# A change to a kernel

A Trainium2 kernel in raw Bass. Each change is traced through the code before it is run; then its result is given, and at the end why.

## The inputs

From the reference program:

~~~python
kernel_name = 'mk_xattn_ffn_d1_seqx_r8_371e19'
~~~

The reference program's inputs, by name, type and shape:

~~~text
x: float32 [32, 64, 128]
ctx_1024: float32 [32, 64, 128]
L0_xattn_Wq: float32 [128, 128]
L0_xattn_bq: float32 [128]
L0_xattn_Wk: float32 [128, 128]
L0_xattn_bk: float32 [128]
L0_xattn_Wv: float32 [128, 128]
L0_xattn_bv: float32 [128]
L0_ffn_gate_w: float32 [128, 8]
L0_ffn_gate_b: float32 [8]
L0_ffn_w1: float32 [8, 128, 1024]
L0_ffn_b1: float32 [8, 1024]
L0_ffn_w2: float32 [8, 512, 128]
L0_ffn_b2: float32 [8, 128]
~~~

## The kernel

This version passes the check below. Parts that the changes do not touch are left out, as marked.

~~~python
from contextlib import ExitStack
import numpy as np
import concourse.bass as bass
from concourse import mybir
F32 = mybir.dt.float32
F32R = mybir.dt.float32r
BF16 = mybir.dt.bfloat16
I32 = mybir.dt.int32
ALU = mybir.AluOpType
ACT = mybir.ActivationFunctionType
AX = mybir.AxisListType.X
P = 128
BATCH, SEQ, D = 32, 64, 128
TOK = BATCH * SEQ
NT = TOK // P
G = NT // 2
SLOTS = SEQ // 2
E = 8
FF = 512
FC = FF // P
CH = 2
XT = 256
MAX_TILES = (CH * TOK - E) // XT + E
HALVES = XT // P
AHEAD = 3
NCOL = HALVES * (MAX_TILES + AHEAD)
HOT_STARTS = (0, NT // 4, NT // 2, NT - NT // 4, NT - NT // 8)
HOT_PARTS = tuple(zip(HOT_STARTS, HOT_STARTS[1:] + (NT,)))
QUAD = D // 4
TURNS = (range(0, 4), range(4, 8), range(8, 12), range(12, 14), range(14, NT))
NEG = -3.0e38
LN_EPS = 1e-5
BACK = ((0, 3), (3, 8), (8, 13), (13, NT))
LOGISTIC_R, LOGISTIC_N = 3.9, 10
_W = [("ident", 128), ("fwd", 2 * 128), ("alt", 2 * 2), ("wave", 1), ("dc", 3 * 128),
      ("inv", 2 * 3 * 128), ("tri", 128), ("ones", 128), ("iota", 128), ("pcol", CH),
      ("rev", E), ("steps", E), ("reset", E * NT), ("dummy", NCOL)]
COL, _at = {}, 0
for _name, _n in _W:
    COL[_name] = (_at, _at + _n)
    _at += _n
NCONST = _at
NFIRST = COL["inv"][0]
FROM_RE = {(0, 0, 0): (0, 1), (0, 0, 1): (2, 1), (1, 0, 0): (2, -1), (1, 0, 1): (0, 1),
           (0, 1, 0): (1, 1), (0, 1, 1): (3, 1), (1, 1, 0): (3, 1), (1, 1, 1): (1, -1)}
FROM_IM = {(0, 0, 0): (1, -1), (0, 0, 1): (3, -1), (1, 0, 0): (3, -1), (1, 0, 1): (1, 1),
           (0, 1, 0): (0, 1), (0, 1, 1): (2, 1), (1, 1, 0): (2, -1), (1, 1, 1): (0, 1)}
def constants():
    sig = lambda v: 1.0 / (1.0 + np.exp(-v))
    decay, base = 0.1, 0.5
    dop, ser, nor = ((1 - decay) * base + decay * sig(v) for v in (0.7, 0.8, 0.6))
    mem_scale = 0.4 * dop + 0.3 * ser + 0.3 * nor
    c = np.zeros((P, NCONST), np.float64)
    def put(name, v):
        c[:, COL[name][0]:COL[name][1]] = np.asarray(v, np.float64).reshape(P, -1)
    s, k = np.arange(SEQ), np.arange(SLOTS)
# ... lines 57 to 81 left out
    put("wave", np.tile(1.0 + 0.1 * wave, 2))
# ... lines 83 to 85 left out
    put("iota", np.tile(np.arange(P), (P, 1)))
    put("pcol", np.arange(P)[:, None] + P * np.arange(CH)[None, :])
    put("rev", np.tile(E - np.arange(E), (P, 1)))
    put("steps", np.tile(XT * np.arange(E), (P, 1)))
    reset = np.ones((P, E, NT))
    reset[:, :, 0] = 0
    put("reset", reset)
# ... lines 93 to 102 left out
class Steps:
    def __init__(self, eng, sem):
        self.eng, self.sem, self.n, self.base = eng, sem, 0, 0
    def done(self, ins):
        ins.then_inc(self.sem, 1)
        self.n += 1
    def settle(self):
        self.eng.wait_ge(self.sem, self.base + self.n)
    def enter(self, at, per_body):
        self.start, self.per_body = self.n, per_body
        self.base, self.n = self.start + at * per_body, 0
    def leave(self, times):
        assert self.n == self.per_body, (self.n, self.per_body)
        self.base, self.n = 0, self.start + times * self.per_body
def build(nc, x, ctx_in, wq, bq, wk, bk, wv, bv, gate_w, gate_b, w1, b1, w2, b2, cst, nyq, out, mem_scale):
    xn_dram = nc.dram_tensor("xn_rows", [TOK, D], F32, kind="Internal").ap()
    y_rows = CH * TOK + P * NCOL
    y_dram = nc.dram_tensor("y_rows", [y_rows, D], F32, kind="Internal").ap()
    tiles = lambda ap: ap.rearrange("(t p) d -> p t d", p=P)
    x_t, ctx_t, out_t, xn_t = tiles(x), tiles(ctx_in), tiles(out), tiles(xn_dram)
    with ExitStack() as ctx:
        def sb(name, shape, dt=F32):
            return ctx.enter_context(nc.sbuf_tensor(name, shape, dt))
        def sem(name):
            return ctx.enter_context(nc.semaphore(name))
        const = sb("const", [P, NCONST])
# ... lines 129 to 148 left out
        w1_spare = sb("w1_spare", [P, 2, 2 * FF])
# ... lines 150 to 153 left out
        b2_sb = sb("b2_sb", [P, E, D])
# ... lines 155 to 157 left out
        spec = sb("spec", [P, 2, 2, 2, P])
# ... lines 159 to 176 left out
        chosen = sb("chosen", [P, E, NT])
        ranks = sb("ranks", [P, E, NT])
        slot_e = sb("slot_e", [P, E, NT])
        ex = sb("ex", [P, 10, E])
        ex2 = sb("ex2", [P, E, E])
        rowsum = sb("rowsum", [P, E], BF16)
        tri_b = sb("tri_b", [P, P], BF16)
        ones_b = sb("ones_b", [P, P], BF16)
        bounds = sb("bounds", [P, E], I32)
        slot = sb("slot", [P, CH * NT])
# ... lines 187 to 192 left out
        hot_val = shared_b[:].bitcast(BF16).rearrange("p (n a c) -> p n a c", a=2, c=NCOL)
        by_choice = lambda ap: ap.rearrange("p (j t) a c -> p j t a c", j=CH)
        row = sb("row", [P, 6, NCOL])
        lists_all = sb("lists_all", [P, MAX_TILES + 2 * AHEAD, 2, HALVES], I32)
        taken, taken_a = sb("taken", [1, 2]), sb("taken_a", [1, 1])
        lists_now = sb("lists_now", [P, 2, 2, HALVES], I32)
        xg, y_sb = spec[:, 0], spec[:, 1]
        xT_hi = sb("xT_hi", [P, XT], F32R)
        xT_lo = sb("xT_lo", [P, XT], F32R)
        act, silu = prod1, prod2
        x_now = sb("x_now", [P, HALVES, D])
# ... lines 204 to 206 left out
        bank = ctx.enter_context(nc.psum_tensor("bank", [P, 8, 512], F32))
        def C(name, rows=P):
            return const[0:rows, COL[name][0]:COL[name][1]]
        def sums_from(m2, s):
            n0 = m2[:, 0].rearrange("p q (c d) -> p q c d", d=QUAD)
            n1 = m2[:, 1].rearrange("p q (c d) -> p q c d", d=QUAD)
            add = s.rearrange("p (q r d) -> p q r d", q=2, d=QUAD)[:, :, 0:5:4]
            sub = s[:, 3 * QUAD:9 * QUAD].rearrange("p (q r d) -> p q r d", q=2, d=QUAD)[:, :, 0:3:2]
            return (add, n0[:, :, ::-1], n1), (sub, n0[:, ::-1, ::-1], n1[:, ::-1])
        const_in, rest_in, ctx_in_s, w_in, small_in = (sem(n) for n in ("const_in", "rest_in", "ctx_in", "w_in", "small_in"))
# ... lines 217 to 223 left out
        v_step, p_step, a_step = sem("v_step"), sem("p_step"), sem("a_step")
# ... lines 225 to 235 left out
        gap_ready, gap_exp, rowsum_ready, counted, bounds_ready, hot_hi_ready, hot_p_ready, hot_c_ready, hots_ready, listed, rows_ready = (
            sem(n) for n in ("gap_ready", "gap_exp", "rowsum_ready", "counted", "bounds_ready", "hot_hi_ready", "hot_p_ready", "hot_c_ready", "hots_ready",
                             "listed", "rows_ready"))
        gathered = [[sem(f"gathered{par}{h}") for h in range(HALVES)] for par in range(2)]
        scattered = [[sem(f"scattered{par}{h}") for h in range(HALVES)] for par in range(2)]
        x_moved, xT_turned, xT_hi_ready, xT_ready, up_done, silu_ready, act_ready, down_done, y_ready = (
            sem(n) for n in ("x_moved", "xT_turned", "xT_hi_ready", "xT_ready", "up_done", "silu_ready", "act_ready", "down_done", "y_ready"))
        lists_taken = sem("lists_taken")
# ... lines 244 to 247 left out
        def _(sp):
            for c in range(2):
                sp.dma_start(x_sb[:, 8 * c:8 * c + 8, :], x_t[:, 8 * c:8 * c + 8, :]).then_inc(x_in[c], 16)
            sp.dma_start(ctx_sb[:], ctx_t).then_inc(ctx_in_s, 16)
            sp.wait_ge(x_in[1], 16)
            sp.dma_start(w1_pair[0], w1[0:2].rearrange("e d h -> d e h")).then_inc(w1_in[0], 16)
            sp.dma_start(const[:, NFIRST:], cst[:, NFIRST:]).then_inc(rest_in, 16)
            sp.wait_ge(padded, 3)
            sp.dma_start(nyq_inv[0:BATCH, :], nyq).then_inc(nyq_in, 16)
            def load_w1(i):
                sp.dma_start(w1_pair[i], w1[2 * i:2 * i + 2].rearrange("e d h -> d e h")).then_inc(w1_in[i], 16)
            load_w1(1)
            sp.dma_start(b2_sb[:].rearrange("p e d -> p (e d)"),
                         b2.rearrange("e d -> (e d)").partition_broadcast(P)).then_inc(small_in, 16)
            sp.dma_start(w2_sb[:], w2.rearrange("e (c f) d -> f (e c) d", f=P)).then_inc(w2_in, 16)
            sp.wait_ge(x1_ready, G)
            load_w1(2)
            for c in range(4):
                sp.wait_ge(xn_ready, 4 * (c + 1))
                sp.dma_start(xn_t[:, 4 * c:4 * c + 4, :], q_sb[:, 4 * c:4 * c + 4, :]).then_inc(xn_out, 16)
            sp.wait_ge(xn_out, 64)
            load_w1(3)
            sp.wait_ge(bounds_ready, 1)
            last = sp.value_load(bounds[0:1, E - 1:E], min_val=E, max_val=MAX_TILES)
            for h in range(HALVES):
                sp.wait_ge(scattered[0][h], ((last + 1) // 2) * 16 + 16)
                sp.wait_ge(scattered[1][h], (last // 2) * 16 + 32)
            sp.wait_ge(w1_ready, E)
            y_back = y_dram[0:CH * TOK].rearrange("(p t j) d -> p t j d", t=NT, j=CH)
            for c, (first, end) in enumerate(BACK):
                sp.dma_start(y_in[:, first:end], y_back[:, first:end]).then_inc(y_in_s[c], 16)
            for c, (first, end) in enumerate(BACK):
                sp.wait_ge(res_ready, c + 1)
                sp.dma_start(out_t[:, first:end, :], res[:, first:end, :]).then_inc(out_done, 16)
            sp.wait_ge(out_done, 64)
        @block.scalar
        def _(a):
            a.dma_start(const[:, 0:NFIRST], cst[:, 0:NFIRST]).then_inc(const_in, 16)
            for i, w in enumerate((wq, wk, wv)):
                a.dma_start(w_raw[:, i, :], w).then_inc(w_in, 16)
            for i, b in enumerate((bq, bk, bv)):
                a.dma_start(bias_col[:, i:i + 1], b.unsqueeze(1)).then_inc(bias_in, 16)
            a.dma_start(b1_rows[:], b1.rearrange("e (c f) -> (e c) f", f=P)).then_inc(b1_in, 16)
            a.dma_start(gw_sb[:], gate_w).then_inc(small_in, 16)
            a.dma_start(gb_sb[:, 0, :], gate_b.partition_broadcast(P)).then_inc(small_in, 16)
            a.wait_ge(var_ready, 1)
            nc.scalar.activation(tok[:, 3, :], tok[:, 2, :], ACT.Sqrt).then_inc(sd_ready, 1)
            nc.scalar.activation(tok[:, 6, :], tok[:, 1, :], ACT.Sqrt, scale=float(D)).then_inc(sd_ready, 1)
            nc.scalar.activation(taken_a[:], tok[0:1, 2, 0:1], ACT.Exp)
            a.wait_ge(norm_ready, 1)
# ... lines 298 to 300 left out
            def to_basis(m, table):
                for (r, ri, c), (part, sign) in table.items():
                    at = r * 128 + ri * 64 + c * QUAD
                    nc.scalar.activation(basis[:, :, m, at:at + QUAD], turned[:, :, part * QUAD:(part + 1) * QUAD],
                                         ACT.Copy, scale=float(sign)).then_inc(basis_ready, 1)
            to_basis(0, FROM_RE)
            to_basis(1, FROM_IM)
            def high_part(e):
                if e % 2 == 0:
                    a.wait_ge(w1_in[e // 2], 16)
                nc.scalar.activation(w1_hi[:, e, :], w1_pair[e // 2][:, e % 2, :], ACT.Copy).then_inc(w1_hi_ready, 1)
            a.wait_ge(scale_ready, 1)
            def normalise(tiles):
                for t in tiles:
                    nc.scalar.activation(q_sb[:, t, :], x_sb[:, t, :], ACT.Identity,
                                         bias=tok[:, 10, t:t + 1], scale=tok[:, 9, t:t + 1]).then_inc(q_ready, 1)
            def keep_spectra(g, par):
                a.wait_ge(dft_done, g + 1)
                nc.scalar.activation(spec[:, par].rearrange("p s r n -> p (s r n)"), bank[:, par, :],
                                     ACT.Copy).then_inc(spec_ready, 1)
            def keep_q(g, par):
                a.wait_ge(qk_done, g + 1)
                nc.scalar.activation(q_basis[:, par, :], bank[:, 2 + par, 0:256], ACT.Copy).then_inc(q_basis_ready, 1)
# ... lines 324 to 345 left out
            def keep_x1T(n, tiles):
                a.wait_ge(x1_turned, n)
                k = len(tiles)
                nc.scalar.activation(x1T[:, tiles[0]:tiles[0] + k, :].rearrange("p t n -> p (t n)"),
                                     bank[:, x1T_bank(tiles[0]), 0:k * P], ACT.Copy).then_inc(x1T_ready, 1)
# ... lines 351 to 370 left out
            def keep_xT_hi(n):
                a.wait_ge(xT_turned, n + 1)
                nc.scalar.activation(xT_hi[:], bank[:, 4, 0:XT], ACT.Copy).then_inc(xT_hi_ready, 1)
# ... lines 374 to 391 left out
        def _(v):
            st = Steps(v, v_step)
            def op(fn, *args, **kw):
                if st.n:
                    st.settle()
                st.done(fn(*args, **kw))
            tt, ts, stt, cp = nc.vector.tensor_tensor, nc.vector.tensor_scalar, nc.vector.scalar_tensor_tensor, nc.vector.tensor_copy
            def ln_moments(part):
                me, mo, ve, vo = (stats[:, part, j] for j in (1, 4, 2, 5))
                st.done(tt(tok[:, 0, part], me, mo, ALU.add))
                st.done(tt(tok[:, 1, part], me, mo, ALU.subtract))
                st.done(tt(tok[:, 2, part], ve, vo, ALU.add))
                st.settle()
                st.done(ts(tok[:, 0, part], tok[:, 0, part], 0.5, None, ALU.mult))
                st.done(tt(tok[:, 1, part], tok[:, 1, part], tok[:, 1, part], ALU.mult))
                op(stt, tok[:, 1, part], tok[:, 1, part], D / 4.0, tok[:, 2, part], ALU.mult, ALU.add)
                st.settle()
                st.done(ts(tok[:, 2, part], tok[:, 1, part], 1.0 / D, LN_EPS, ALU.mult, ALU.add))
                return ts(tok[:, 1, part], tok[:, 1, part], 1.0 / D, None, ALU.mult)
            def ln_rstd(part):
                st.done(nc.vector.reciprocal(tok[:, 4, part], tok[:, 3, part]))
                op(tt, tok[:, 5, part], tok[:, 4, part], tok[:, 4, part], ALU.mult)
                op(tt, tok[:, 5, part], tok[:, 5, part], tok[:, 2, part], ALU.mult)
                op(ts, tok[:, 5, part], tok[:, 5, part], -0.5, 1.5, ALU.mult, ALU.add)
                op(tt, tok[:, 4, part], tok[:, 4, part], tok[:, 5, part], ALU.mult)
# ... lines 417 to 452 left out
            def low_part(e):
                if e < 2:
                    v.wait_ge(w1_first_hi, e + 1)
                else:
                    v.wait_ge(w1_hi_ready, e - 1)
                tt(w1_lo[:, e, :], w1_pair[e // 2][:, e % 2, :], w1_hi[:, e, :].bitcast(F32), ALU.subtract).then_inc(w1_ready, 1)
# ... lines 459 to 465 left out
            def multiply(left, right, prod, rows=P):
                n = prod.shape[1]
                for j in range(2):
                    l = left[:, :, j * QUAD:(j + 1) * QUAD].unsqueeze(2).to_broadcast([rows, n, 4, QUAD])
                    r = right[:, 128 * j:128 * j + 128].rearrange("p (m c) -> p m c", c=QUAD).unsqueeze(
                        1).to_broadcast([rows, n, 4, QUAD])
                    o = prod[:, :, 128 * j:128 * j + 128].rearrange("p n (m c) -> p n m c", c=QUAD)
                    last = tt(o, l, r, ALU.mult)
                return last
            def combine(half, dst):
                h = half[:].rearrange("p (i q) n -> p i q n", i=2)
                st.done(tt(dst[:, :, 0, :], h[:, :, 0, 0:64], h[:, :, 1, 64:128], ALU.subtract))
                st.done(tt(dst[:, :, 1, :], h[:, :, 0, 64:128], h[:, :, 1, 0:64], ALU.add))
            def residual(g, par):
                v.wait_ge(att_done, g + 1)
                pair = bass.ds(2 * g, 2)
                tt(x1_sb[:, pair, :], x_sb[:, pair, :], bank[:, 6 + par, 0:256].rearrange("p (t d) -> p t d", t=2),
                   ALU.add).then_inc(x1_ready, 1)
            def residual_stats(g):
                v.wait_ge(x1_ready, g + 1)
                for j in range(2):
                    st.done(nc.vector.bn_stats(stats[:, bass.ds(2 * g + j, 1), :], x1_sb[:, bass.ds(2 * g + j, 1), :]))
            def add_halves(prod, half):
                st.done(tt(half[:], prod[:, :, 0:128], prod[:, :, 128:256], ALU.add))
# ... lines 490 to 511 left out
            def combine_n(dst):
                st.done(tt(half_n[:], prod_n[:, :, 0:128], prod_n[:, :, 128:256], ALU.add))
                st.settle()
                tt(dst[:, 0, :], half_n[:, 0, 0:64], half_n[:, 1, 64:128], ALU.subtract).then_inc(nyq_sums, 1)
                tt(dst[:, 1, :], half_n[:, 0, 64:128], half_n[:, 1, 0:64], ALU.add).then_inc(nyq_sums, 1)
# ... lines 517 to 520 left out
            def nyquist_v():
                v.wait_ge(nyq_sums, 2)
                st.done(multiply(mat_n, bank[0:BATCH, 7, 128:384], prod_n, BATCH))
# ... lines 524 to 562 left out
            def choose(src, best, onehot):
                op(nc.vector.tensor_reduce, best, src, AX, ALU.max)
                op(tt, rt[:, 0], src, over_e(best), ALU.is_equal)
                op(tt, rt[:, 1], rt[:, 0], rev, ALU.mult)
                op(nc.vector.tensor_reduce, tok[:, 14, :], rt[:, 1], AX, ALU.max)
                op(tt, onehot, rev, over_e(tok[:, 14, :]), ALU.is_equal)
# ... lines 569 to 573 left out
            st.done(tt(chosen[:], by_e(hot[:, 0]), by_e(hot[:, 1]), ALU.add))
            tt(tok[:, 12, :], tok[:, 15, :], tok[:, 11, :], ALU.subtract).then_inc(gap_ready, 1)
            op(nc.vector.tensor_tensor_scan, ranks[:].rearrange("p e t -> p (e t)"), C("reset"),
               chosen[:].rearrange("p e t -> p (e t)"), 0.0, ALU.mult, ALU.add)
            st.settle()
            cp(rowsum[:], ranks[:, :, NT - 1]).then_inc(rowsum_ready, 1)
            v.wait_ge(counted, 1)
            op(cp, ex[:, 0, :], bank[:, 3, E:2 * E])
            op(tt, ex2[:], ex[:, 0, :].unsqueeze(2).to_broadcast([P, E, E]),
               C("steps").unsqueeze(1).to_broadcast([P, E, E]), ALU.is_gt)
            op(nc.vector.tensor_reduce, ex[:, 1, :], ex2[:], AX, ALU.add)
            op(ts, ex[:, 1, :], ex[:, 1, :], 1.0, None, ALU.max)
            op(nc.vector.tensor_tensor_scan, ex[:, 2, :], C("ones")[:, 0:E], ex[:, 1, :], 0.0, ALU.mult, ALU.add)
            op(tt, ex[:, 3, :], ex[:, 2, :], ex[:, 1, :], ALU.subtract)
            cp(bounds[:], ex[:, 2, :]).then_inc(bounds_ready, 1)
            op(stt, ex[:, 4, :], ex[:, 3, :], float(XT), bank[:, 3, 0:E], ALU.mult, ALU.add)
            op(tt, slot_e[:], ranks[:], chosen[:], ALU.subtract)
            op(tt, slot_e[:], slot_e[:], ex[:, 4, :].unsqueeze(2).to_broadcast([P, E, NT]), ALU.add)
            st.settle()
# ... lines 593 to 603 left out
            for j in range(CH):
                n = slice(j * NT, (j + 1) * NT)
                shape_hi = [P, NT, NCOL]
                tt(hot_hi[:, n], iota_b[:, 0:NCOL].unsqueeze(1).to_broadcast(shape_hi),
                   slot_f[:, 0, n].unsqueeze(2).to_broadcast(shape_hi), ALU.is_equal).then_inc(hot_hi_ready, 1)
            slot_lo = slot_f[:, 1, :].rearrange("p (j t) -> p j t", j=CH)
            for first, end in HOT_PARTS:
                shape_lo = [P, CH, end - first, P]
                tt(hot_lo.rearrange("p (j t) q -> p j t q", j=CH)[:, :, first:end],
                   iota_b[:].unsqueeze(1).unsqueeze(1).to_broadcast(shape_lo),
                   slot_lo[:, :, first:end].unsqueeze(3).to_broadcast(shape_lo), ALU.is_equal).then_inc(hots_ready, 1)
            by_tile = lambda ap: ap.rearrange("p (t h) -> p t h", h=HALVES)
            v.wait_ge(listed, 1)
            op(cp, row[:, 5, :], bank[:, 7, 0:NCOL])
            st.settle()
            st.done(stt(row[:, 0, :], bank[:, 7, NCOL:2 * NCOL], float(P), row[:, 5, :], ALU.mult, ALU.add))
            st.done(ts(row[:, 3, :], row[:, 5, :], float(P), float(-P), ALU.is_ge, ALU.mult))
            op(stt, row[:, 4, :], row[:, 0, :], float(-P), row[:, 3, :], ALU.add, ALU.add)
            st.done(stt(row[:, 1, :], bank[:, 7, NCOL:2 * NCOL], 0.0, C("dummy"), ALU.is_equal, ALU.mult))
            st.settle()
            ts(lists_all[:, 0:MAX_TILES + AHEAD, 0, :], by_tile(row[:, 4, :]), 0.0, None, ALU.max).then_inc(rows_ready, 1)
            op(ts, row[:, 5, :], row[:, 5, :], float(NT), -1.0, ALU.mult, ALU.add)
            op(tt, row[:, 5, :], row[:, 5, :], bank[:, 7, NCOL:2 * NCOL], ALU.add)
            op(stt, row[:, 2, :], row[:, 3, :], (CH * NT - 1.0 / P) / CH, row[:, 5, :], ALU.mult, ALU.add)
            st.settle()
            stt(lists_all[:, AHEAD:, 1, :], by_tile(row[:, 2, :]), float(CH), by_tile(row[:, 1, :]), ALU.mult, ALU.add).then_inc(rows_ready, 1)
            def keep_xT(n):
                v.wait_ge(xT_hi_ready, n + 1)
                tt(xT_lo[:], bank[:, 4, 0:XT], xT_hi[:].bitcast(F32), ALU.subtract).then_inc(xT_ready, 1)
            def move_x(n):
                cp(x_now[:], xg[:, bass.ds(n % 2, 1)].rearrange("p o h d -> p (o h) d")).then_inc(x_moved, 1)
            def end_of(e):
                return v.value_load(bounds[0:1, e:e + 1], min_val=e + 1, max_val=MAX_TILES)
            v.wait_ge(bounds_ready, 1)
            ends = [end_of(0), end_of(1)]
            v.wait_ge(w1_ready, 2)
            for e in range(2, 4):
                low_part(e)
            for h in range(HALVES):
                v.wait_ge(gathered[0][h], 16)
            move_x(0)
            keep_xT(0)
            for h in range(HALVES):
                v.wait_ge(gathered[1][h], 16)
            move_x(1)
            ends.append(end_of(2))
            for e in range(E):
                with v.Fori(ends[e - 1] if e else 0, ends[e]) as t:
                    v.wait_ge(down_done, t + 1)
                    for c in range(FC):
                        v.wait_ge(silu_ready, FC * t + c + 1)
                        stt(act[:, c, :], bank[:, c, 0:XT], b1_col[:, e * 2 * FC + c:e * 2 * FC + c + 1],
                            silu[:, c, :], ALU.add, ALU.mult).then_inc(act_ready, 1)
                    keep_xT(t + 1)
                    v.wait_ge(down_done, t + 2)
                    for h in range(HALVES):
                        v.wait_ge(scattered[0][h], (t // 2) * 16 + 16)
                        v.wait_ge(scattered[1][h], ((t + 1) // 2) * 16 + 16)
                    tt(y_sb[:, bass.ds(t % 2, 1)].rearrange("p o h d -> p (o h) d"), bank[:, 5:7, 0:D],
                       b2_sb[:, e:e + 1, :].to_broadcast([P, HALVES, D]), ALU.add).then_inc(y_ready, 1)
                    for h in range(HALVES):
                        v.wait_ge(gathered[0][h], (t // 2) * 16 + 32)
                        v.wait_ge(gathered[1][h], ((t + 1) // 2) * 16 + 16)
                    move_x(t + 2)
                if e < 4:
                    low_part(e + 4)
                if e + 3 < E:
                    ends.append(end_of(e + 3))
            v.wait_ge(gap_exp, 1)
            op(ts, tok[:, 5, :], tok[:, 13, :], 1.0, None, ALU.add)
            op(nc.vector.reciprocal, tok[:, 6, :], tok[:, 5, :])
# ... lines 675 to 677 left out
            for c, (first, end) in enumerate(BACK):
# ... lines 679 to 681 left out
                st.settle()
                v.wait_ge(second_ready, end)
                tt(res[:, first:end, :], res[:, first:end, :], y_in[:, first:end, 1, :], ALU.add).then_inc(res_ready, 1)
        @block.gpsimd
        def _(p):
# ... lines 687 to 689 left out
            copy = nc.gpsimd.tensor_copy
            def chain(fn, *args):
                if st.n:
                    st.settle()
                st.done(fn(*args))
# ... lines 695 to 697 left out
            st.settle()
            tt(bias_part[:, 6:9], bias_rest[:], bias_part[:, 3:6], ALU.subtract).then_inc(bias_split, 1)
            def finish(g, par):
                h = half2[:].rearrange("p (i q) n -> p i q n", i=2)
                p.wait_ge(prod2_ready, g + 1)
                tt(half2[:], prod2[:, :, 0:128], prod2[:, :, 128:256], ALU.add).then_inc(half2_ready, 1)
                p.wait_ge(half2_ready, g + 1)
                st.done(tt(mat2[:, :, 0, :], h[:, :, 0, 0:64], h[:, :, 1, 64:128], ALU.subtract))
                st.done(tt(mat2[:, :, 1, :], h[:, :, 0, 64:128], h[:, :, 1, 0:64], ALU.add))
                st.settle()
                if g >= 2:
                    p.wait_ge(att_done, g - 1)
                (o, n0, n1), (o2, m0, m1) = sums_from(mat2, sums[:, par])
                st.done(tt(o, n0, n1, ALU.add))
                tt(o2, m0, m1, ALU.subtract).then_inc(sums_ready, 1)
                st.settle()
            for g in range(G - 1):
                finish(g, g % 2)
            for n, (par, h) in enumerate((par, h) for par, h in ((0, 0), (0, 1), (1, 0), (1, 1), (1, 0), (1, 1))):
                at = CH * TOK + P * HALVES * MAX_TILES + 32 * n
                p.dma_start(y_dram[at:at + 32], const[0:32, 0:D]).then_inc(scattered[par][h], 16)
            p.wait_ge(bounds_ready, 1)
            last = p.value_load(bounds[0:1, E - 1:E], min_val=E, max_val=MAX_TILES)
            p.wait_ge(rows_ready, 1)
            def take_waits(cell):
                tt(taken[:, cell:cell + 1], C("pcol", 1)[:, 0:1], C("pcol", 1)[:, 0:1], ALU.add)
            def gather(par, offsets):
                for h in range(HALVES):
                    nc.gpsimd.indirect_dma_start(
                        out=xg[:, par, h, :], out_offset=None, in_=xn_dram,
                        in_offset=bass.IndirectOffsetOnAxis(ap=offsets[:, h:h + 1], axis=0)).then_inc(gathered[par][h], 16)
            def take_lists(t, par, pair):
                p.wait_ge(x_moved, t + 2)
                for h in range(HALVES):
                    p.wait_ge(scattered[par][h], 16 * pair + 16 * (1 + par))
                nc.gpsimd.tensor_copy(lists_now[:, par], lists_all[:, bass.ds(t + AHEAD, 1)].rearrange(
                    "p o k h -> p (o k) h")).then_inc(lists_taken, 1)
                p.wait_ge(lists_taken, t + 1)
            def scatter(t, par):
                p.wait_ge(y_ready, t + 2)
                take_waits(1)
                for h in range(HALVES):
                    nc.gpsimd.indirect_dma_start(
                        out=y_dram, out_offset=bass.IndirectOffsetOnAxis(ap=lists_now[:, par, 1, h:h + 1], axis=0),
                        in_=y_sb[:, par, h, :], in_offset=None).then_inc(scattered[par][h], 16)
            p.wait_ge(xn_out, 64)
            gather(0, lists_all[:, 0, 0])
            gather(1, lists_all[:, 1, 0])
            p.wait_ge(x_moved, 1)
            gather(0, lists_all[:, 2, 0])
            p.wait_ge(rows_ready, 2)
            with p.Fori(0, last // 2) as i:
                for par in range(2):
                    t = 2 * i + par
                    take_lists(t, par, i)
                    take_waits(0)
                    gather(1 - par, lists_now[:, par, 0])
                    scatter(t, par)
            with p.If(last % 2 == 1):
                take_lists(last - 1, 0, last // 2)
                scatter(last - 1, 0)
        @block.tensor
        def _(pe):
            pe.sem_inc(act_ready, FC)
# ... lines 762 to 765 left out
            def keep_warm(times):
                for _ in range(times):
                    mm(bank[:, 0, 0:256], warm[:, 0:P], warm[:], start=True, stop=True)
            pe.wait_ge(warm_ready, 1)
            keep_warm(64)
            pe.wait_ge(const_in, 16)
            pe.wait_ge(w_in, 48)
            for i in range(3):
                last = tr(bank[:, 6, i * D:(i + 1) * D], w_raw[:, i, :], ident)
            last.then_inc(w_turned, 1)
            def nyquist(s, src, tiles):
                for t in tiles:
                    if s == 0:
                        pe.wait_ge(q_ready, t + 1)
                    last = mm(bank[:, 7, s * BATCH + 2 * t:s * BATCH + 2 * t + 2], src[:, t, :],
                              C("alt")[:, 2 * s:2 * s + 2], start=True, stop=True, skip_group_check=True)
                return last
# ... lines 783 to 792 left out
            def dft(g):
                if g >= 2:
                    pe.wait_ge(spec_ready, g - 1)
                y = bank[:, g % 2, :].rearrange("p (s r n) -> p s r n", s=2, r=2)
                for s, src in ((1, ctx_sb), (0, q_sb)):
                    if s == 0:
                        pe.wait_ge(q_ready, 2 * g + 2)
                    for j in range(2):
                        last = mm(y[:, s, :, 64 * j:64 * j + 64], src[:, 2 * g + j, :],
                                  C("fwd")[:, 128 * s:128 * s + 128].rearrange("p (r n) -> p r n", r=2), start=True, stop=True)
                last.then_inc(dft_done, 1)
# ... lines 804 to 836 left out
            def turn_x1(groups):
                for tiles in groups:
                    for t in tiles:
                        pe.wait_ge(x1_ready, t // 2 + 1)
                        at = (t - tiles[0]) * P
                        last = tr(bank[:, x1T_bank(t), at:at + P], x1_sb[:, t, :], ident)
                    last.then_inc(x1_turned, 1)
            def gate_sum():
                pe.wait_ge(prod2_ready, G - 1)
                pe.wait_ge(small_in, 48)
                mm(bank[:, 4, NT * E:(NT + 1) * E], C("ones"), gw_sb[:], start=True, stop=True).then_inc(gate_done, 1)
            def gate(groups):
                for tiles in groups:
                    pe.wait_ge(x1T_ready, TURNS.index(tiles) + 1)
                    for t in tiles:
                        mm(bank[:, 4, t * E:(t + 1) * E], x1T[:, t, :], gw_sb[:], start=True, stop=True).then_inc(gate_done, 1)
# ... lines 853 to 910 left out
            def turn_x():
                for h in range(HALVES):
                    last = tr(bank[:, 4, h * P:(h + 1) * P], x_now[:, h, :], ident)
                last.then_inc(xT_turned, 1)
            def heat(times):
                for _ in range(times):
                    mm(bank[:, 0, 0:256], ident, C("fwd"), start=True, stop=True)
# ... lines 918 to 946 left out
_INS = ["x", "ctx_1024", "L0_xattn_Wq", "L0_xattn_bq", "L0_xattn_Wk", "L0_xattn_bk", "L0_xattn_Wv", "L0_xattn_bv",
        "L0_ffn_gate_w", "L0_ffn_gate_b", "L0_ffn_w1", "L0_ffn_b1", "L0_ffn_w2", "L0_ffn_b2"]
def kernel(**inputs):
# ... lines 950 to 953 left out
    for name in _INS:
# ... lines 955 to 958 left out
        args.append(nc.dram_tensor(f"in_{name}", arr.shape, mybir.dt.from_np(arr.dtype), kind="ExternalInput").ap())
    cst, nyq, mem_scale = constants()
    for name, arr in (("const_table", cst), ("const_nyquist", nyq)):
        arrays[name] = arr
        args.append(nc.dram_tensor(name, arr.shape, F32, kind="ExternalInput").ap())
    out = nc.dram_tensor("out_0", (TOK, D), F32, kind="ExternalOutput").ap()
# ... lines 965 to 968 left out
~~~

## The check

Each version is built for the chip and then run in the instruction-level simulator with its race detector on. The run must end, and the outputs must be finite and agree with the reference within bounds. A version can fail by a data race, a semaphore race, a deadlock, NaN or inf, wrong values, a read of memory that it has not written, or a refusal by the build. The simulator fills memory that was never written with NaN and refuses most reads of bytes that still belong to an earlier tile.

## Change 1, to the kernel above

~~~diff
--- before.py
+++ after.py
@@ -22,8 +22,12 @@
 XT = 256
 MAX_TILES = (CH * TOK - E) // XT + E
 HALVES = XT // P
-AHEAD = 3
-NCOL = HALVES * (MAX_TILES + AHEAD)
+MIN_BLOCKS, MAX_BLOCKS = CH * TOK // P, (CH * TOK - E) // P + E
+XSLOTS, YSLOTS = 8, 4
+AHEAD = XSLOTS + 1
+NCOL = MAX_BLOCKS + 10
+PARTS = TOK // P
+X_BASE, Y_BASE = 64, 80
 HOT_STARTS = (0, NT // 4, NT // 2, NT - NT // 4, NT - NT // 8)
 HOT_PARTS = tuple(zip(HOT_STARTS, HOT_STARTS[1:] + (NT,)))
 QUAD = D // 4
@@ -34,7 +38,7 @@
 LOGISTIC_R, LOGISTIC_N = 3.9, 10
 _W = [("ident", 128), ("fwd", 2 * 128), ("alt", 2 * 2), ("wave", 1), ("dc", 3 * 128),
       ("inv", 2 * 3 * 128), ("tri", 128), ("ones", 128), ("iota", 128), ("pcol", CH),
-      ("rev", E), ("steps", E), ("reset", E * NT), ("dummy", NCOL)]
+      ("rev", E), ("steps", PARTS), ("reset", E * NT), ("dummy", NCOL), ("place", 7 * (E + 1))]
 COL, _at = {}, 0
 for _name, _n in _W:
     COL[_name] = (_at, _at + _n)
@@ -86,7 +90,13 @@
     put("iota", np.tile(np.arange(P), (P, 1)))
     put("pcol", np.arange(P)[:, None] + P * np.arange(CH)[None, :])
     put("rev", np.tile(E - np.arange(E), (P, 1)))
-    put("steps", np.tile(XT * np.arange(E), (P, 1)))
+    put("steps", np.tile(P * np.arange(PARTS), (P, 1)))
+    place = np.zeros((7, E + 1))
+    place[0], place[1], place[2], place[3] = 65, 512, 32, 256
+    place[4] = [64] * (E - 1) + [0, 2]
+    place[5] = [1] * (E + 1)
+    place[6] = [64 ** (e % 3) for e in range(E + 1)]
+    put("place", np.tile(place.reshape(-1), (P, 1)))
     reset = np.ones((P, E, NT))
     reset[:, :, 0] = 0
     put("reset", reset)
@@ -116,7 +126,7 @@
         self.base, self.n = 0, self.start + times * self.per_body
 def build(nc, x, ctx_in, wq, bq, wk, bk, wv, bv, gate_w, gate_b, w1, b1, w2, b2, cst, nyq, out, mem_scale):
     xn_dram = nc.dram_tensor("xn_rows", [TOK, D], F32, kind="Internal").ap()
-    y_rows = CH * TOK + P * NCOL
+    y_rows = CH * TOK + P * NCOL + X_BASE + Y_BASE
     y_dram = nc.dram_tensor("y_rows", [y_rows, D], F32, kind="Internal").ap()
     tiles = lambda ap: ap.rearrange("(t p) d -> p t d", p=P)
     x_t, ctx_t, out_t, xn_t = tiles(x), tiles(ctx_in), tiles(out), tiles(xn_dram)
@@ -177,8 +187,10 @@
         chosen = sb("chosen", [P, E, NT])
         ranks = sb("ranks", [P, E, NT])
         slot_e = sb("slot_e", [P, E, NT])
-        ex = sb("ex", [P, 10, E])
-        ex2 = sb("ex2", [P, E, E])
+        ex = sb("ex", [P, 8, E])
+        ex2 = sb("ex2", [P, E, PARTS])
+        place = sb("place", [1, 6, E + 1])
+        where = sb("where", [1, E + 4], I32)
         rowsum = sb("rowsum", [P, E], BF16)
         tri_b = sb("tri_b", [P, P], BF16)
         ones_b = sb("ones_b", [P, P], BF16)
@@ -193,10 +205,11 @@
         hot_val = shared_b[:].bitcast(BF16).rearrange("p (n a c) -> p n a c", a=2, c=NCOL)
         by_choice = lambda ap: ap.rearrange("p (j t) a c -> p j t a c", j=CH)
         row = sb("row", [P, 6, NCOL])
-        lists_all = sb("lists_all", [P, MAX_TILES + 2 * AHEAD, 2, HALVES], I32)
-        taken, taken_a = sb("taken", [1, 2]), sb("taken_a", [1, 1])
-        lists_now = sb("lists_now", [P, 2, 2, HALVES], I32)
-        xg, y_sb = spec[:, 0], spec[:, 1]
+        lists_all = sb("lists_all", [P, NCOL + AHEAD, 2], I32)
+        taken_a = sb("taken_a", [1, 1])
+        lists_now = sb("lists_now", [P, 4, 2, 2], I32)
+        xg = spec[:].rearrange("p a s r n -> p (a s r) n")
+        y_sb = w1_spare[:, 0, 0:YSLOTS * D].rearrange("p (k d) -> p k d", d=D)
         xT_hi = sb("xT_hi", [P, XT], F32R)
         xT_lo = sb("xT_lo", [P, XT], F32R)
         act, silu = prod1, prod2
@@ -236,8 +249,9 @@
         gap_ready, gap_exp, rowsum_ready, counted, bounds_ready, hot_hi_ready, hot_p_ready, hot_c_ready, hots_ready, listed, rows_ready = (
             sem(n) for n in ("gap_ready", "gap_exp", "rowsum_ready", "counted", "bounds_ready", "hot_hi_ready", "hot_p_ready", "hot_c_ready", "hots_ready",
                              "listed", "rows_ready"))
-        gathered = [[sem(f"gathered{par}{h}") for h in range(HALVES)] for par in range(2)]
-        scattered = [[sem(f"scattered{par}{h}") for h in range(HALVES)] for par in range(2)]
+        gathered = [sem(f"gathered{r}") for r in range(2)]
+        scattered = [sem(f"scattered{r}") for r in range(2)]
+        where_ready, passed = sem("where_ready"), sem("passed")
         x_moved, xT_turned, xT_hi_ready, xT_ready, up_done, silu_ready, act_ready, down_done, y_ready = (
             sem(n) for n in ("x_moved", "xT_turned", "xT_hi_ready", "xT_ready", "up_done", "silu_ready", "act_ready", "down_done", "y_ready"))
         lists_taken = sem("lists_taken")
@@ -267,11 +281,10 @@
                 sp.dma_start(xn_t[:, 4 * c:4 * c + 4, :], q_sb[:, 4 * c:4 * c + 4, :]).then_inc(xn_out, 16)
             sp.wait_ge(xn_out, 64)
             load_w1(3)
-            sp.wait_ge(bounds_ready, 1)
-            last = sp.value_load(bounds[0:1, E - 1:E], min_val=E, max_val=MAX_TILES)
-            for h in range(HALVES):
-                sp.wait_ge(scattered[0][h], ((last + 1) // 2) * 16 + 16)
-                sp.wait_ge(scattered[1][h], (last // 2) * 16 + 32)
+            sp.wait_ge(where_ready, 1)
+            count = sp.value_load(where[0:1, E + 3:E + 4], min_val=MIN_BLOCKS + 2, max_val=MAX_BLOCKS + 2)
+            for r in range(2):
+                sp.wait_ge(scattered[r], ((count + (3 - r)) // 2) * 16 + (Y_BASE - 32))
             sp.wait_ge(w1_ready, E)
             y_back = y_dram[0:CH * TOK].rearrange("(p t j) d -> p t j d", t=NT, j=CH)
             for c, (first, end) in enumerate(BACK):
@@ -578,15 +591,19 @@
             st.settle()
             cp(rowsum[:], ranks[:, :, NT - 1]).then_inc(rowsum_ready, 1)
             v.wait_ge(counted, 1)
-            op(cp, ex[:, 0, :], bank[:, 3, E:2 * E])
-            op(tt, ex2[:], ex[:, 0, :].unsqueeze(2).to_broadcast([P, E, E]),
-               C("steps").unsqueeze(1).to_broadcast([P, E, E]), ALU.is_gt)
-            op(nc.vector.tensor_reduce, ex[:, 1, :], ex2[:], AX, ALU.add)
-            op(ts, ex[:, 1, :], ex[:, 1, :], 1.0, None, ALU.max)
-            op(nc.vector.tensor_tensor_scan, ex[:, 2, :], C("ones")[:, 0:E], ex[:, 1, :], 0.0, ALU.mult, ALU.add)
-            op(tt, ex[:, 3, :], ex[:, 2, :], ex[:, 1, :], ALU.subtract)
+            op(tt, ex2[:], bank[:, 3, E:2 * E].unsqueeze(2).to_broadcast([P, E, PARTS]),
+               C("steps").unsqueeze(1).to_broadcast([P, E, PARTS]), ALU.is_gt)
+            st.settle()
+            st.done(nc.vector.tensor_reduce(ex[:, 0, :], ex2[:, :, 0::2], AX, ALU.add))
+            st.done(nc.vector.tensor_reduce(ex[:, 1, :], ex2[:], AX, ALU.add))
+            op(ts, ex[:, 0:2, :], ex[:, 0:2, :], 1.0, None, ALU.max)
+            st.settle()
+            for i in range(2):
+                st.done(nc.vector.tensor_tensor_scan(ex[:, 2 + i, :], C("ones")[:, 0:E], ex[:, i, :], 0.0, ALU.mult, ALU.add))
+            st.settle()
             cp(bounds[:], ex[:, 2, :]).then_inc(bounds_ready, 1)
-            op(stt, ex[:, 4, :], ex[:, 3, :], float(XT), bank[:, 3, 0:E], ALU.mult, ALU.add)
+            st.done(tt(ex[:, 4, :], ex[:, 3, :], ex[:, 1, :], ALU.subtract))
+            op(stt, ex[:, 4, :], ex[:, 4, :], float(P), bank[:, 3, 0:E], ALU.mult, ALU.add)
             op(tt, slot_e[:], ranks[:], chosen[:], ALU.subtract)
             op(tt, slot_e[:], slot_e[:], ex[:, 4, :].unsqueeze(2).to_broadcast([P, E, NT]), ALU.add)
             st.settle()
@@ -612,7 +629,6 @@
                 tt(hot_lo.rearrange("p (j t) q -> p j t q", j=CH)[:, :, first:end],
                    iota_b[:].unsqueeze(1).unsqueeze(1).to_broadcast(shape_lo),
                    slot_lo[:, :, first:end].unsqueeze(3).to_broadcast(shape_lo), ALU.is_equal).then_inc(hots_ready, 1)
-            by_tile = lambda ap: ap.rearrange("p (t h) -> p t h", h=HALVES)
             v.wait_ge(listed, 1)
             op(cp, row[:, 5, :], bank[:, 7, 0:NCOL])
             st.settle()
@@ -621,34 +637,40 @@
             op(stt, row[:, 4, :], row[:, 0, :], float(-P), row[:, 3, :], ALU.add, ALU.add)
             st.done(stt(row[:, 1, :], bank[:, 7, NCOL:2 * NCOL], 0.0, C("dummy"), ALU.is_equal, ALU.mult))
             st.settle()
-            ts(lists_all[:, 0:MAX_TILES + AHEAD, 0, :], by_tile(row[:, 4, :]), 0.0, None, ALU.max).then_inc(rows_ready, 1)
+            ts(lists_all[:, 0:NCOL, 0], row[:, 4, :], 0.0, None, ALU.max).then_inc(rows_ready, 1)
             op(ts, row[:, 5, :], row[:, 5, :], float(NT), -1.0, ALU.mult, ALU.add)
             op(tt, row[:, 5, :], row[:, 5, :], bank[:, 7, NCOL:2 * NCOL], ALU.add)
             op(stt, row[:, 2, :], row[:, 3, :], (CH * NT - 1.0 / P) / CH, row[:, 5, :], ALU.mult, ALU.add)
             st.settle()
-            stt(lists_all[:, AHEAD:, 1, :], by_tile(row[:, 2, :]), float(CH), by_tile(row[:, 1, :]), ALU.mult, ALU.add).then_inc(rows_ready, 1)
+            stt(lists_all[:, AHEAD:, 1], row[:, 2, :], float(CH), row[:, 1, :], ALU.mult, ALU.add).then_inc(rows_ready, 1)
             def keep_xT(n):
                 v.wait_ge(xT_hi_ready, n + 1)
                 tt(xT_lo[:], bank[:, 4, 0:XT], xT_hi[:].bitcast(F32), ALU.subtract).then_inc(xT_ready, 1)
-            def move_x(n):
-                cp(x_now[:], xg[:, bass.ds(n % 2, 1)].rearrange("p o h d -> p (o h) d")).then_inc(x_moved, 1)
-            def end_of(e):
-                return v.value_load(bounds[0:1, e:e + 1], min_val=e + 1, max_val=MAX_TILES)
-            v.wait_ge(bounds_ready, 1)
-            ends = [end_of(0), end_of(1)]
+            def move_x(slots):
+                for h in range(HALVES):
+                    last = cp(x_now[:, h:h + 1, :], xg[:, bass.ds(slots[h], 1), :])
+                last.then_inc(x_moved, 1)
+            def place_of(e):
+                w = v.value_load(where[0:1, e:e + 1], min_val=0, max_val=64 ** 3 - 1)
+                return w % 32, (w // 32) % 16, w // 512
+            v.wait_ge(where_ready, 1)
+            places = [place_of(0), place_of(1)]
             v.wait_ge(w1_ready, 2)
             for e in range(2, 4):
                 low_part(e)
-            for h in range(HALVES):
-                v.wait_ge(gathered[0][h], 16)
-            move_x(0)
+            for r in range(2):
+                v.wait_ge(gathered[r], X_BASE + 16)
+            move_x([0, 1])
             keep_xT(0)
-            for h in range(HALVES):
-                v.wait_ge(gathered[1][h], 16)
-            move_x(1)
-            ends.append(end_of(2))
+            places.append(place_of(2))
             for e in range(E):
-                with v.Fori(ends[e - 1] if e else 0, ends[e]) as t:
+                end, back, odd = places[e]
+                with v.Fori(places[e - 1][0] if e else 0, end) as t:
+                    first = 2 * t + back
+                    for r in range(2):
+                        v.wait_ge(gathered[r], ((first + (5 - r)) // 2) * 16)
+                    ahead = first + 2 + ((t + odd) // 64) * (XSLOTS - 1)
+                    move_x([ahead % XSLOTS, (ahead + 1) % XSLOTS])
                     v.wait_ge(down_done, t + 1)
                     for c in range(FC):
                         v.wait_ge(silu_ready, FC * t + c + 1)
@@ -656,19 +678,18 @@
                             silu[:, c, :], ALU.add, ALU.mult).then_inc(act_ready, 1)
                     keep_xT(t + 1)
                     v.wait_ge(down_done, t + 2)
+                    for r in range(2):
+                        v.wait_ge(scattered[r], ((first + (1 - r)) // 2) * 16)
                     for h in range(HALVES):
-                        v.wait_ge(scattered[0][h], (t // 2) * 16 + 16)
-                        v.wait_ge(scattered[1][h], ((t + 1) // 2) * 16 + 16)
-                    tt(y_sb[:, bass.ds(t % 2, 1)].rearrange("p o h d -> p (o h) d"), bank[:, 5:7, 0:D],
-                       b2_sb[:, e:e + 1, :].to_broadcast([P, HALVES, D]), ALU.add).then_inc(y_ready, 1)
-                    for h in range(HALVES):
-                        v.wait_ge(gathered[0][h], (t // 2) * 16 + 32)
-                        v.wait_ge(gathered[1][h], ((t + 1) // 2) * 16 + 16)
-                    move_x(t + 2)
+                        y = tt(y_sb[:, bass.ds((first + h) % YSLOTS, 1), :], bank[:, 5 + h:6 + h, 0:D],
+                               b2_sb[:, e:e + 1, :], ALU.add)
+                    y.then_inc(y_ready, 1)
                 if e < 4:
                     low_part(e + 4)
                 if e + 3 < E:
-                    ends.append(end_of(e + 3))
+                    places.append(place_of(e + 3))
+            v.wait_ge(y_ready, places[E - 1][0] + 1)
+            v.sem_inc(y_ready, 4)
             v.wait_ge(gap_exp, 1)
             op(ts, tok[:, 5, :], tok[:, 13, :], 1.0, None, ALU.add)
             op(nc.vector.reciprocal, tok[:, 6, :], tok[:, 5, :])
@@ -711,51 +732,97 @@
                 st.done(tt(o, n0, n1, ALU.add))
                 tt(o2, m0, m1, ALU.subtract).then_inc(sums_ready, 1)
                 st.settle()
+            p.wait_ge(const_in, 16)
+            at = CH * TOK + P * NCOL + CH
+            for s, base in zip(gathered + scattered, (X_BASE, X_BASE, Y_BASE, Y_BASE)):
+                for _ in range(base // 16):
+                    p.dma_start(y_dram[at:at + 1], const[0:1, 0:D]).then_inc(s, 16)
+                    at += 1
             for g in range(G - 1):
                 finish(g, g % 2)
-            for n, (par, h) in enumerate((par, h) for par, h in ((0, 0), (0, 1), (1, 0), (1, 1), (1, 0), (1, 1))):
-                at = CH * TOK + P * HALVES * MAX_TILES + 32 * n
-                p.dma_start(y_dram[at:at + 32], const[0:32, 0:D]).then_inc(scattered[par][h], 16)
+            table = C("place", 1).rearrange("p (k e) -> p k e", e=E + 1)
+            pl = lambda i, n=E: place[:, i, 0:n]
             p.wait_ge(bounds_ready, 1)
-            last = p.value_load(bounds[0:1, E - 1:E], min_val=E, max_val=MAX_TILES)
+            tiles_end, blocks_end = ex[0:1, 2, :], ex[0:1, 3, :]
+            chain(tt, pl(0), tiles_end, tiles_end, ALU.add)
+            chain(tt, pl(0), pl(0), blocks_end, ALU.subtract)
+            st.done(tt(pl(1, 1), tiles_end[:, 0:1], tiles_end[:, 0:1], ALU.subtract))
+            chain(copy, place[:, 1, 1:E], pl(0, E - 1))
+            chain(tt, pl(2), pl(0), pl(1), ALU.subtract)
+            st.done(tt(pl(3), table[:, 0, 0:E], tiles_end, ALU.subtract))
+            chain(tt, pl(1), pl(1), table[:, 2, 0:E], ALU.mult)
+            chain(tt, pl(3), pl(3), pl(2), ALU.mult)
+            st.done(tt(pl(1), table[:, 3, 0:E], pl(1), ALU.subtract))
+            chain(tt, pl(3), pl(3), table[:, 1, 0:E], ALU.mult)
+            chain(tt, pl(3), pl(3), pl(1), ALU.add)
+            chain(tt, pl(3), pl(3), tiles_end, ALU.add)
+            chain(copy, where[:, 0:E], pl(3))
+            st.done(tt(pl(4), table[:, 4, 0:E], blocks_end, ALU.subtract))
+            chain(tt, pl(5, 1), tiles_end[:, 0:1], tiles_end[:, 0:1], ALU.subtract)
+            chain(copy, place[:, 5, E - 1:E], pl(5, 1))
+            chain(copy, place[:, 5, E:E + 1], pl(5, 1))
+            chain(tt, pl(5, E - 1), pl(4, E - 1), pl(2, E - 1), ALU.mult)
+            chain(tt, pl(5, E + 1), pl(5, E + 1), table[:, 6, :], ALU.mult)
+            three = place[:, 5, :].rearrange("p (a b) -> p b a", b=3)
+            chain(tt, place[:, 4, 0:3], three[:, 0], three[:, 1], ALU.add)
+            chain(tt, place[:, 4, 0:3], place[:, 4, 0:3], three[:, 2], ALU.add)
+            chain(tt, place[:, 4, 3:4], blocks_end[:, E - 1:E], table[:, 4, E:E + 1], ALU.add)
+            st.settle()
+            copy(where[:, E:E + 4], place[:, 4, 0:4]).then_inc(where_ready, 1)
+            p.wait_ge(where_ready, 1)
+            words = [p.value_load(where[0:1, E + a:E + a + 1], min_val=0, max_val=64 ** 3 - 1) for a in range(3)]
+            odd = [(words[n // 3] // 64 ** (n % 3)) % 64 for n in range(E - 1)]
+            groups = (p.value_load(where[0:1, E + 3:E + 4], min_val=MIN_BLOCKS + 2, max_val=MAX_BLOCKS + 2)) // XSLOTS
             p.wait_ge(rows_ready, 1)
-            def take_waits(cell):
-                tt(taken[:, cell:cell + 1], C("pcol", 1)[:, 0:1], C("pcol", 1)[:, 0:1], ALU.add)
-            def gather(par, offsets):
-                for h in range(HALVES):
-                    nc.gpsimd.indirect_dma_start(
-                        out=xg[:, par, h, :], out_offset=None, in_=xn_dram,
-                        in_offset=bass.IndirectOffsetOnAxis(ap=offsets[:, h:h + 1], axis=0)).then_inc(gathered[par][h], 16)
-            def take_lists(t, par, pair):
-                p.wait_ge(x_moved, t + 2)
-                for h in range(HALVES):
-                    p.wait_ge(scattered[par][h], 16 * pair + 16 * (1 + par))
-                nc.gpsimd.tensor_copy(lists_now[:, par], lists_all[:, bass.ds(t + AHEAD, 1)].rearrange(
-                    "p o k h -> p (o k) h")).then_inc(lists_taken, 1)
-                p.wait_ge(lists_taken, t + 1)
-            def scatter(t, par):
-                p.wait_ge(y_ready, t + 2)
-                take_waits(1)
-                for h in range(HALVES):
-                    nc.gpsimd.indirect_dma_start(
-                        out=y_dram, out_offset=bass.IndirectOffsetOnAxis(ap=lists_now[:, par, 1, h:h + 1], axis=0),
-                        in_=y_sb[:, par, h, :], in_offset=None).then_inc(scattered[par][h], 16)
+            def gather(offsets, into, r):
+                nc.gpsimd.indirect_dma_start(
+                    out=into, out_offset=None, in_=xn_dram,
+                    in_offset=bass.IndirectOffsetOnAxis(ap=offsets, axis=0)).then_inc(gathered[r], 16)
+            def scatter(k, pair, r):
+                n = k
+                for z in odd:
+                    n = n + (k + z) // 64
+                p.wait_ge(y_ready, n // 2 + 2)
+                p.wait_ge(scattered[r], (k // 2) * 16 + Y_BASE)
+                p.sem_inc(passed, 1)
+                nc.gpsimd.indirect_dma_start(
+                    out=y_dram, out_offset=bass.IndirectOffsetOnAxis(ap=lists_now[:, pair, r, 1:2], axis=0),
+                    in_=y_sb[:, (2 * pair + r) % YSLOTS, :], in_offset=None).then_inc(scattered[r], 16)
+            def take_lists(k, pair, kinds, n, at):
+                nc.gpsimd.tensor_copy(lists_now[:, pair, 0:n, kinds], lists_all[:, bass.ds(k + AHEAD, n), kinds]).then_inc(lists_taken, 1)
+                p.wait_ge(lists_taken, at)
             p.wait_ge(xn_out, 64)
-            gather(0, lists_all[:, 0, 0])
-            gather(1, lists_all[:, 1, 0])
+            for j in range(XSLOTS):
+                if j >= 2:
+                    p.wait_ge(gathered[j % 2], X_BASE + 16 * (j // 2))
+                gather(lists_all[:, j, 0:1], xg[:, j, :], j % 2)
             p.wait_ge(x_moved, 1)
-            gather(0, lists_all[:, 2, 0])
+            p.wait_ge(gathered[0], X_BASE + 16 * (XSLOTS // 2))
+            gather(lists_all[:, XSLOTS, 0:1], xg[:, 0, :], 0)
             p.wait_ge(rows_ready, 2)
-            with p.Fori(0, last // 2) as i:
-                for par in range(2):
-                    t = 2 * i + par
-                    take_lists(t, par, i)
-                    take_waits(0)
-                    gather(1 - par, lists_now[:, par, 0])
-                    scatter(t, par)
-            with p.If(last % 2 == 1):
-                take_lists(last - 1, 0, last // 2)
-                scatter(last - 1, 0)
+            with p.Fori(0, groups) as i:
+                for pair in range(XSLOTS // 2):
+                    k = XSLOTS * i + 2 * pair
+                    p.wait_ge(gathered[1], (4 * i + (pair + 1)) * 16 + X_BASE)
+                    p.wait_ge(gathered[0], (4 * i + (pair + 2)) * 16 + X_BASE)
+                    for r in range(2):
+                        p.wait_ge(scattered[r], (4 * i + pair) * 16 + (Y_BASE - 48))
+                    take_lists(k, pair, slice(0, 2), 2, 4 * i + (pair + 1))
+                    for r in range(2):
+                        slot = (2 * pair + r + 1) % XSLOTS
+                        scatter(k + r, pair, r)
+                        p.wait_ge(gathered[1 - r], ((k + (r + AHEAD)) // 2) * 16 + X_BASE)
+                        p.sem_inc(passed, 1)
+                        gather(lists_now[:, pair, r, 0:1], xg[:, slot, :], 1 - r)
+            for pair, n in ((0, 2), (1, 2), (2, 1)):
+                k = XSLOTS * groups + 2 * pair
+                for r in range(2):
+                    p.wait_ge(scattered[r], (k // 2) * 16 + (Y_BASE - 48))
+                p.wait_ge(gathered[1], (k // 2 + 1) * 16 + X_BASE)
+                p.wait_ge(gathered[0], (k // 2 + 2) * 16 + X_BASE)
+                take_lists(k, pair, slice(1, 2), n, 4 * groups + (pair + 1))
+                for r in range(n):
+                    scatter(k + r, pair, r)
         @block.tensor
         def _(pe):
             pe.sem_inc(act_ready, FC)
~~~

### Trace

1. The hunks, in order.
   - Constants: NCOL becomes 39+10 = 49 (was 52), AHEAD 9, PARTS 16, X_BASE 64, Y_BASE 80. `steps` has 16 entries and `place` is a new 7x9 table.
   - `y_rows` grows by 144.
   - Buffers: `ex`, `ex2`, `place`, `where`, `lists_all` [58,2], `lists_now` [4,2,2]. `xg` is all eight rows of `spec`, and `y_sb` is `w1_spare[:,0,0:512]`.
   - Semaphores: `gathered` and `scattered` two each, plus `where_ready` and `passed`.
   - SP: a new final wait.
   - Vector: block counts, list writes, `move_x`, `place_of`, the expert loop, and a closing `sem_inc(y_ready, 4)`.
   - GpSimd: 18 base DMAs, packed words, gather, scatter and tail.

2. Counts. 4096 rows over 8 experts give at most 4088//128+8 = 39 blocks and 23 tiles, and at least 32 blocks. `steps` holds 0..1920 and a count is at most 2048, so 16 compares suffice; `0::2` counts 256-row tiles. For each expert 2*tiles-blocks is 0 or 1, also for an empty expert, because of the max with 1.0.

3. Words on GpSimd. `pl(0)` is the inclusive count of odd experts, `pl(1)` the exclusive one, `pl(2)` the flag. `where[e]` = 512*odd*(65-end) + 256 - 32*excl + end. Decoded: end at most 23, back = 8-excl in 1..8, and 0 or 65-end. The largest is near 33000, exact in fp32 and below 64**3. Is any operand read unsettled? `chain` settles before each op; each `st.done(tt(...))` reads values settled by the chain before it; the last copy follows `st.settle()`.

4. Three-digit words. `place[:,5]` holds (64-blocks_end)*odd for e<7 and zeros for e=7 and 8, times 64**(e%3). The `(a b)` view with b=3 sums each triple into one word, at most 63*4161 < 262144. `place[:,4,3]` becomes blocks+2, between 34 and 41 as `value_load` states.

5. Who orders GpSimd's read of `place` in const? The columns lie past NFIRST, and GpSimd waits only for `const_in` itself. It also waits for `bounds_ready`, raised by Vector after it read `C("steps")` from the same DMA. Vector's own `rest_in` wait is left out, but the chain runs through it. `ex[:,2]` and `ex[:,3]` are settled before `bounds_ready`; the printed later writes go to `ex[:,4]`.

6. Vector loop positions. `first = 2t + 8 - excl`, so block b = first-8, and the +8 matches the base of 64 (four units per parity). The wait for r=0 is (b+13)//2 units = 4 + evens below b+4; for r=1, 4 + odds below b+4. Both blocks of tile t+1 have landed before `move_x`. In an odd expert's last tile (t+65-end)//64 = 1, so ahead = first+9, which is first+1 modulo 8, the next expert's start.

7. Can `move_x` overwrite `x_now` while PE still reads it? `keep_xT(t)` waited for `xT_hi_ready`, which follows `xT_turned` for that tile, so the transposes are over. `x_moved` ends at tiles+1 instead of tiles+2. `keep_xT(t+1)` needs only tile index `tiles`, hence the value tiles+1. PE's wait is left out.

8. Gather slots. Block m=k+r+9 goes to slot (2*pair+r+1)%8 = m%8 on parity 1-r. Is slot m-8 = k+r+1 free? `scatter(k+r)` first waits for the y of the tile holding k+r, and that iteration already moved the next tile. So block k+r+1 has been read, also as the surplus half of an odd tile. Block 8 waits for `x_moved >= 1` and for four earlier even gathers.

9. One gather in flight per semaphore? Before block m the wait is (m//2)*16+64, exactly all predecessors of that parity. Scatter waits (k//2)*16+80, likewise. The Trainium skill's DMA page says two DMAs in flight on one semaphore make intermediate values meaningless; these waits keep one in flight.

10. The base DMAs are not serialised: five on each `scattered`. Vector at t=0 waits for 64, and GpSimd's early `take_lists` waits for 32, 48 and 64. Can a partial sum meet them? Likely not: both engines have by then waited for gathers issued after the base DMAs on the same GpSimd queue, and each DMA engine's +1 lands after its earlier writes. The first real scatter waits for 80, hence for all five. On `gathered` the first wait is 80, all four base DMAs plus the first gather. No data depends on the loose waits.

11. y slots. Before writing b and b+1, Vector needs scatters up to b-3. For r=0, (b+9)//2 units = 5 + evens below b-2; for r=1, (b+8)//2 = 5 + odds below b-2. Slots b%4 and (b+1)%4 are therefore free. After an odd tile the surplus half sits in slot b+1; the next tile rewrites it. For that block n counts the finished odd expert, so scatter waits for the next tile.

12. `lists_now[pair]` reuse after eight blocks. Gathers k+1 and k+2 used it: odd units k/2+1 and even units k/2+2, the values waited for. Scatters k-8 and k-7 need k/2-3 units plus 80, which is the -48 expression. `lists_taken` runs 4i+pair+1, and 4*groups+1..3 in the tail.

13. Ends. With B blocks, groups=(B+2)//8, and 8g+5 scatters cover B up to 8g+5. At B=8g-2 the last surplus k=8g+4 needs at most y_ready tiles+5. Vector reaches tiles+1 (the initial 1 is implied by the old t+2 wait; its line is left out) and adds 4, exactly enough. Vector's last tile needs gather B+2, issued after scatter B-7, so no cycle. List rows in the loop reach 48, the last x row; tail y rows reach 53 of 58.

14. SP waits for evens(B)*16+80 and odds(B)*16+80, so every real row has landed. Surplus scatters may still run, but `row[:,1]` sends empty columns to dummy rows; the table's values are left out. They read `y_sb`, which the printed lines write no more. Base DMA rows start at 4096+6272+2 and take 18, within `y_rows`.

15. Is `w1_spare[:,0]` still holding weights? `w1_pair` is left out. Pairs 0 and 1 load early without a buffer to free; `low_part(0..3)` precedes the loop, and each y write there follows a wait on `down_done`. Whether `res` or `y_in` overlays it cannot be seen.

16. Shapes and engines. The block compare takes one PSUM input; GpSimd touches SBUF only. `taken` goes with its only printed uses. SBUF growth is a few hundred bytes.

17. The riskiest new access is the refill of an `xg` slot; `p.wait_ge(y_ready, n // 2 + 2)` closes it. What remains are the loose base waits and the hidden overlays. The printed arithmetic agrees at every end, so the forecast is a pass.

Verdict before the run: it passes the check (chance of passing: 72 in 100).

### Result

The version passed the check.

## Why change 1 passed

A near version failed with a data race:

~~~text
RaceCondition: Single-core race (core 0)
READ(place) without proper synchronization with prior op WRITE(place) which is Pool instruction #46, but this READ is only synchronized with Pool instructions through #45.
Prior Instruction I-2180 :  PL TensorTensor wait:S[p_step]>=25 out=[dt.float32@place_set:[[54, 1], [1, 8]]] in=[dt.float32@place_set:[[54, 1], [1, 8]], dt.float32@ex_set+24:[[64, 1], [1, 8]]] op=AluOpType.subtract  update:S[p_step]++1
Current Instruction I-2181 :  PL TensorTensor out=[dt.float32@place_set+9:[[54, 1], [1, 1]]] in=[dt.float32@place_set:[[54, 1], [1, 1]], dt.float32@place_set:[[54, 1], [1, 1]]] op=AluOpType.subtract  update:S[p_step]++1
~~~

From that version to this one (the hunks that bear on the fault; 3 others are left out):

~~~diff
--- before.py
+++ after.py
@@ -743,5 +747,5 @@
             chain(tt, pl(0), tiles_end, tiles_end, ALU.add)
             chain(tt, pl(0), pl(0), blocks_end, ALU.subtract)
-            st.done(tt(pl(1, 1), pl(0, 1), pl(0, 1), ALU.subtract))
+            st.done(tt(pl(1, 1), tiles_end[:, 0:1], tiles_end[:, 0:1], ALU.subtract))
             chain(copy, place[:, 1, 1:E], pl(0, E - 1))
             chain(tt, pl(2), pl(0), pl(1), ALU.subtract)
@@ -753,5 +757,5 @@
             chain(tt, pl(3), pl(3), pl(1), ALU.add)
             chain(tt, pl(3), pl(3), tiles_end, ALU.add)
-            st.done(copy(where[:, 0:E], pl(3)))
+            chain(copy, where[:, 0:E], pl(3))
             st.done(tt(pl(4), table[:, 4, 0:E], blocks_end, ALU.subtract))
             chain(tt, pl(5, 1), tiles_end[:, 0:1], tiles_end[:, 0:1], ALU.subtract)
~~~

The risky place is the short arithmetic on Pool, where results in `place` feed later instructions, often the very next one. `chain` calls `st.settle()` first; a bare `st.done(tt(...))` waits for nothing, so its operands must already be settled. The message supplies the rule: a READ must be synchronized with the prior op's WRITE, even on one engine.

In the near version, I-2180 is the chained `pl(0)` minus `blocks_end`. I-2181 follows with no wait and runs `tt(pl(1, 1), pl(0, 1), pl(0, 1), ALU.subtract)`. It reads `place`, which Pool instruction #46 has just written, while it is synchronized only through #45.

The passing line makes the same zero from `tiles_end[:, 0:1]`. That lies in `ex`, which Vector settled before raising `bounds_ready`, and Pool waits for `bounds_ready`. Its output cell, row 1 of `place`, is not one that I-2180 writes, and the next `chain` settles before reading either.

The near version's `st.done(copy(where[:, 0:E], pl(3)))` had the same form, reading `pl(3)` straight after the chained add. `chain(copy, where[:, 0:E], pl(3))` closes it; the message does not name that pair.

On a chip. No chip run of this version is shown, and a pass in the simulator leaves that open.

The trace in hindsight. The forecast was right. Step 3 decided it: it asked whether any operand is read unsettled. That is the near version's fault, although step 17 named the `xg` refill as riskiest. Step 3's reason for the bare `st.done` calls is false for three of the four: they read only `const` and `ex`, which the wait on `bounds_ready` orders. Only the one that reads `pl(1)` depends on the chain before it, and a chain settles what was issued before it, not its own result.

Step 1 is false on `y_rows`: the added terms are 144, but `P * NCOL` falls by 384, so the total shrinks by 240, from 10752 to 10512. The bound in step 14 still holds.

Step 13 is false in one case: "Vector's last tile needs gather B+2" holds when the last expert has an odd block count. When it is even, b is B-2 and the waits reach block B+1.

The pass settles, for the simulator, the loose base waits of step 10 and the hidden overlays of step 15. Steps 5, 7, 13, 14 and 15 rested partly on left-out lines.

To carry over. When a change adds a chain of small Pool instructions on one buffer, check at each link issued without a settle that none of its operands was written by an instruction issued since the last settle.
